# A change to a kernel

A Trainium2 kernel in raw Bass. Each change is traced through the code before it is run; then its result is given, and at the end why.

## The inputs

The reference program's inputs, by name, type and shape:

~~~text
x: float32 [4, 512, 128]
ctx_1024: float32 [4, 77, 128]
L0_attn_Wq: float32 [128, 128]
L0_attn_Wk: float32 [128, 128]
L0_attn_Wv: float32 [128, 128]
L0_attn_Wo: float32 [128, 128]
L0_xattn_Wq: float32 [128, 128]
L0_xattn_bq: float32 [128]
L0_xattn_Wk: float32 [128, 128]
L0_xattn_bk: float32 [128]
L0_xattn_Wv: float32 [128, 128]
L0_xattn_bv: float32 [128]
L0_xattn_Wo: float32 [128, 128]
L0_xattn_bo: float32 [128]
L0_ffn_gate_w: float32 [8, 128]
L0_ffn_w1: float32 [8, 128, 256]
L0_ffn_w2: float32 [8, 256, 128]
L0_ffn_w3: float32 [8, 128, 256]
L1_attn_Wq: float32 [128, 128]
L1_attn_Wk: float32 [128, 128]
L1_attn_Wv: float32 [128, 128]
L1_attn_Wo: float32 [128, 128]
L1_attn_bo: float32 [128]
L1_attn_proj: float32 [16, 32, 8]
L1_xattn_ln_gamma: float32 [128]
L1_xattn_ln_beta: float32 [128]
L1_xattn_w_q: float32 [128, 1024]
L1_xattn_w_kv: float32 [128, 2048]
L1_xattn_w_out: float32 [1024, 128]
L1_xattn_b_out: float32 [128]
L1_xattn_gate: float32 [1]
L1_ffn_scores: float32 [512, 8]
L1_ffn_expert_weights: float32 [512, 2]
L1_ffn_expert_indices: int32 [512, 2]
L1_ffn_w1: float32 [8, 128, 512]
L1_ffn_w2: float32 [8, 512, 128]
L1_ffn_bias: float32 [128]
L2_attn_Wq: float32 [1024, 128]
L2_attn_Wk: float32 [1024, 128]
L2_attn_Wv: float32 [1024, 128]
L2_attn_pre_proj: float32 [16, 16]
L2_attn_post_proj: float32 [16, 16]
L2_attn_mem_k: float32 [16, 64, 64]
L2_attn_mem_v: float32 [16, 64, 64]
L2_attn_Wout: float32 [128, 1024]
L2_attn_bout: float32 [128]
L2_xattn_w_q: float32 [128, 128]
L2_xattn_b_q: float32 [128]
L2_xattn_w_k: float32 [128, 128]
L2_xattn_b_k: float32 [128]
L2_xattn_w_v: float32 [128, 128]
L2_xattn_b_v: float32 [128]
L2_xattn_w_o: float32 [128, 128]
L2_xattn_b_o: float32 [128]
L2_ffn_wr: float32 [128, 8]
L2_ffn_br: float32 [8]
L2_ffn_w1: float32 [8, 128, 512]
L2_ffn_b1: float32 [8, 512]
L2_ffn_w2: float32 [8, 512, 128]
L2_ffn_b2: float32 [8, 128]
L3_attn_Wq: float32 [128, 128]
L3_attn_bq: float32 [128]
L3_attn_Wk: float32 [128, 128]
L3_attn_bk: float32 [128]
L3_attn_Wv: float32 [128, 128]
L3_attn_bv: float32 [128]
L3_attn_Wo: float32 [128, 128]
L3_attn_bo: float32 [128]
L3_attn_prior_lambda: float32 []
L3_xattn_Wq: float32 [128, 128]
L3_xattn_Wk: float32 [128, 128]
L3_xattn_Wv: float32 [128, 128]
L3_xattn_Wo: float32 [128, 128]
L3_xattn_bo: float32 [128]
L3_ffn_router_w: float32 [8, 128]
L3_ffn_experts_bias: float32 [8]
L3_ffn_w1: float32 [8, 128, 256]
L3_ffn_w3: float32 [8, 128, 256]
L3_ffn_w2: float32 [8, 256, 128]
L3_ffn_sw1: float32 [1, 128, 256]
L3_ffn_sw3: float32 [1, 128, 256]
L3_ffn_sw2: float32 [1, 256, 128]
~~~

## The kernel

This version passes the check below. Parts that the changes do not touch are left out, as marked.

~~~python
from contextlib import ExitStack
import numpy as np
import concourse.bass as bass
from concourse import mybir
F32 = mybir.dt.float32
I32 = mybir.dt.int32
ALU = mybir.AluOpType
ACT = mybir.ActivationFunctionType
AX = mybir.AxisListType.X
P = 128
D = 128
B = 4
S = 512
NT = S // P
NH = 16
SC = 77
E = 8
BANK = 512
# ... lines 19 to 21 left out
def columns(*pieces):
    at, out = 0, {}
# ... lines 24 to 31 left out
FAVOR, NFAVOR = columns(("wq", D), ("wk", D), ("wv", D), ("wo", D), ("proj", 32), ("blk", D * 4), ("blkh", NH * 4))
ATT64, NATT64 = columns(("wq", 1024), ("wk", 1024), ("wv", 1024), ("wo", 1024), ("bq", 8), ("bk", 8),
                        ("gamma", D), ("beta", D), ("gate", 1))
TALK, NTALK = columns(("wq", 1024), ("wk", 1024), ("wv", 1024), ("wo", 1024), ("memk", 512), ("memv", 1024),
# ... lines 36 to 43 left out
ROWS, NROWS = columns(("zero", D), ("x0_bv", D), ("x0_bo", D), ("a1_bo", D), ("x1_bo", D), ("f1_b", D), ("a2_bo", D),
# ... lines 45 to 47 left out
class Core:
    def row(self, name, at=0, n=None):
        c, w = ROWS[name]
        return self.rows[0:1, c + at:c + at + (w if n is None else n)]
    def const(self, name):
        c, w = CONST[name]
        return self.consts[:, c:c + w]
class Chain:
    def __init__(self, engine, sem):
        self.engine, self.sem, self.n = engine, sem, 0
    def done(self, ins):
        ins.then_inc(self.sem, 1)
        self.n += 1
    def wait(self):
        self.engine.wait_ge(self.sem, self.n)
class Step:
    def __init__(self, core, ctx, index, pieces):
        self.core, self.nc, self.ctx, self.index = core, core.nc, ctx, index
        self.pieces = pieces
# ... lines 67 to 69 left out
    def piece(self, name):
        c, w = self.pieces[name]
        return self.w[:, c:c + w]
    def sb(self, name, shape, dt=F32):
        return self.ctx.enter_context(self.nc.sbuf_tensor(f"{name}_{self.index}", shape, dt))
    def ps(self, name, shape):
        return self.ctx.enter_context(self.nc.psum_tensor(f"{name}_{self.index}", shape, F32))
    def sem(self, name):
        s = self.ctx.enter_context(self.nc.semaphore(f"{name}_{self.index}", num=FIRST_SEM + len(self.sems)))
        self.sems.append(s)
        return s
    def end_pass(self):
        nums = sorted(s.num for s in self.sems)
        assert nums == list(range(nums[0], nums[-1] + 1)), nums
        self.nc.all_engine_barrier(sems_to_clear=range(nums[0], nums[-1] + 1))
def begin(core, index, step):
    nc = core.nc
    with nc.Block() as block:
        @block.sync
        def _(sp):
            k = core.order.index(index)
            if k + 1 < len(core.order):
                nxt = core.order[k + 1]
                sp.dma_start(core.arena[nxt % 2][:, 0:WIDTHS[nxt]], core.packed[nxt]).then_inc(core.arrived[nxt % 2], 16)
            sp.wait_ge(core.arrived[index % 2], 16 * (k // 2 + 1))
class Norm:
    def __init__(self, st, affine=False):
        self.st, self.affine = st, affine
        self.xnT = st.sb("xnT", [P, S])
# ... lines 99 to 101 left out
        self.turned = st.sem("ln_turned")
# ... lines 103 to 105 left out
        core = self.st.core
# ... lines 107 to 114 left out
    def normalise(self, dve, chain, src):
        core = self.st.core
        dve.wait_ge(self.rstd_ready, self.round)
        for t in range(NT):
            chain.done(dve.tensor_scalar(core.xn[:, t, :], src[:, t, :], core.ln_mv[:, t, 0:1], core.ln_rstd[:, t:t + 1],
                                         ALU.subtract, ALU.mult))
# ... lines 121 to 136 left out
        core = self.st.core
# ... lines 138 to 149 left out
def normalise_first(core, name):
    with ExitStack() as ctx:
        st = Step(core, ctx, name, {})
        norm = Norm(st)
        done = st.sem("dve_done")
        with core.nc.Block() as block:
            @block.vector
            def _(dve):
                chain = Chain(dve, done)
                norm.statistics(dve, chain, core.X[:, 0])
                norm.normalise(dve, chain, core.X[:, 0])
            @block.gpsimd
            def _(pool):
                norm.gpsimd(pool)
        st.end_pass()
def self_attention(core, index, pieces, rows, rope):
    nc = core.nc
    dh = 8
    scale = float(dh) ** -0.5
    NU = NH * NT
    width = [P * (t + 1) if rope else S for t in range(NT)]
    TURN, KEEP, WEIGH = 4, 4, 8
    NSC, NPR, NPT = 3, 6, 6
    with ExitStack() as ctx:
        st = Step(core, ctx, index, pieces)
        norm = Norm(st)
        QT, KT, VT = st.sb("QT", [P, S]), st.sb("KT", [P, S]), st.sb("VT", [P, S])
        KM = st.sb("KM", [P, NH, S])
# ... lines 178 to 181 left out
        sc = st.sb("sc", [P, NSC, S])
        pr = st.sb("pr", [P, NPR, S])
        PTs = st.sb("PTs", [P, NPT, S])
        low = st.sb("low", [P, NU])
        den, rden = st.sb("den", [P, NH, NT]), st.sb("rden", [P, NH, NT])
        O, OT = st.sb("O", [P, NT, D]), st.sb("OT", [P, S])
        ps_s = st.ps("ps_s", [P, 3, BANK])
        ps_t = st.ps("ps_t", [P, 3, BANK])
        ps_o = st.ps("ps_o", [P, BANK])
# ... lines 191 to 194 left out
        scored, shifted = st.sem("scored"), st.sem("shifted")
        exped, turned, kept_a, kept_v, weighted = (st.sem(n) for n in ("exped", "turned", "kept_a", "kept_v", "weighted"))
        o_ready, o_turned, oT_ready, out_made, v_turned, v_ready = (st.sem(n) for n in (
            "o_ready", "o_turned", "oT_ready", "out_made", "v_turned", "v_ready"))
        ident = core.const("ident")
# ... lines 200 to 202 left out
        else:
            addend_v = addend
            with nc.Block() as block:
                @block.vector
                def _(dve):
                    gauss = st.piece("gauss").rearrange("p (t s) -> p t s", t=NT)
                    for t in range(NT):
                        dve.tensor_scalar(addend[:, t, :], gauss[:, t, :], st.piece("lam"), -1.0, ALU.mult, ALU.mult)
        def kept(engine, u):
            engine.wait_ge(kept_v if u % 2 else kept_a, u // 2 + 1)
        with nc.Fori(0, B) as b:
            with nc.Block() as block:
                @block.gpsimd
                def _(pool):
                    norm.gpsimd(pool)
                @block.tensor
                def _(pe):
# ... lines 220 to 231 left out
                    for step in range(NU + WEIGH):
# ... lines 233 to 242 left out
                        if 0 <= u < NU:
                            t = u % NT
                            pe.wait_ge(exped, u + 1)
# ... lines 246 to 249 left out
                            ins.then_inc(turned, 1)
                        u = step - WEIGH
                        if u >= 0:
# ... lines 253 to 260 left out
                            ins.then_inc(weighted, 1)
                    for t in range(NT):
                        pe.wait_ge(o_ready, t + 1)
                        ins = pe.transpose(ps_m[:, t * P:(t + 1) * P], O[:, t, :], ident)
                    ins.then_inc(o_turned, 1)
                    pe.wait_ge(oT_ready, 1)
# ... lines 267 to 269 left out
                    ins.then_inc(out_made, 1)
                @block.scalar
                def _(act):
                    norm.scalar(act, ps_m)
                    dest = (raw[:, 0, :], raw[:, 1, :]) if rope else (QT[:], KT[:])
                    for n, i in enumerate((1, 0)):
                        act.wait_ge(qkv_made, n + 1)
                        act.activation(dest[i], ps_s[:, i, :], ACT.Identity, bias=st.piece(("bq", "bk")[i])).then_inc(qkv_kept, 1)
                    act.wait_ge(qkv_made, 3)
                    act.activation(VT[:], ps_s[:, 2, :], ACT.Identity, bias=st.piece("bv")).then_inc(qkv_kept, 1)
                    for step in range(NU + KEEP):
                        u = step
                        if u < NU:
                            h, t = divmod(u, NT)
                            act.wait_ge(shifted, u + 1)
                            if u >= NPR:
                                act.wait_ge(turned, u - NPR + 1)
                            act.activation(pr[:, u % NPR, 0:width[t]], sc[:, u % NSC, 0:width[t]], ACT.Exp,
                                           bias=low[:, u:u + 1], scale=-1.0, accum_out=den[:, h, t:t + 1]).then_inc(exped, 1)
                        u = step - KEEP
                        if u >= 0 and u % 2 == 0:
                            act.wait_ge(turned, u + 1)
                            if u >= NPT:
                                act.wait_ge(weighted, u - NPT + 1)
                            n = width[u % NT]
                            act.activation(PTs[:, u % NPT, 0:n], ps_t[:, u % 3, 0:n], ACT.Copy).then_inc(kept_a, 1)
                    act.wait_ge(o_turned, 1)
                    act.activation(OT[:], ps_m[:], ACT.Copy).then_inc(oT_ready, 1)
                @block.vector
                def _(dve):
                    chain = Chain(dve, dve_done)
                    if rope:
                        for n, i in enumerate((1, 0)):
                            dve.wait_ge(qkv_kept, n + 1)
                            chain.done(dve.tensor_tensor((QT, KT)[i][:], raw[:, i, :], st.piece("cos"), ALU.mult))
                            dve.wait_ge(swapped, n + 1)
                            chain.done(dve.tensor_tensor(rot[:, i, :], ps_t[:, i, :], st.piece("sin"), ALU.mult))
                        chain.wait()
                        chain.done(dve.tensor_tensor(KT[:], KT[:], rot[:, 1, :], ALU.add))
                        dve.tensor_tensor(QT[:], QT[:], rot[:, 0, :], ALU.add).then_inc(keys_ready, 1)
                        chain.wait()
                    else:
                        dve.wait_ge(qkv_kept, 2)
                    def mask_keys(h):
                        dve.tensor_scalar(KM[:, h, :], KT[:], core.const("head8")[:, h:h + 1], -scale, ALU.mult,
                                          ALU.mult).then_inc(keys_ready, 1)
                    mask_keys(0)
                    mask_keys(1)
                    dve.wait_ge(v_turned, 1)
                    dve.tensor_copy(Vt[:].rearrange("p t d -> p (t d)"), ps_m[:]).then_inc(v_ready, 1)
                    for step in range(NU + KEEP):
                        u = step
                        if u < NU:
                            h, t = divmod(u, NT)
                            if t == 0 and h + 2 < NH:
                                mask_keys(h + 2)
                            dve.wait_ge(scored, u + 1)
                            if u >= NSC:
                                dve.wait_ge(exped, u - NSC + 1)
                            dve.tensor_tensor_reduce(sc[:, u % NSC, 0:width[t]], ps_s[:, u % 3, 0:width[t]],
                                                     addend_v[:, t, 0:width[t]], 1.0, BIG, ALU.add, ALU.min,
                                                     low[:, u:u + 1]).then_inc(shifted, 1)
                        u = step - KEEP
                        if u >= 0 and u % 2 == 1:
                            dve.wait_ge(turned, u + 1)
                            if u >= NPT:
                                dve.wait_ge(weighted, u - NPT + 1)
                            n = width[u % NT]
                            dve.tensor_copy(PTs[:, u % NPT, 0:n], ps_t[:, u % 3, 0:n]).then_inc(kept_v, 1)
                        if step == NU - 8:
                            norm.next_statistics(dve, chain, b)
                        if step == NU - 4:
                            norm.next_normalise(dve, chain, b)
                    dve.wait_ge(exped, NU)
                    chain.done(dve.reciprocal(rden[:].rearrange("p h t -> p (h t)"), den[:].rearrange("p h t -> p (h t)")))
                    chain.wait()
                    dve.wait_ge(weighted, NU)
                    ov = O[:].rearrange("p t (h d) -> p t h d", h=NH)
                    pv = ps_o[:].rearrange("p (t h d) -> p t h d", t=NT, h=NH)
                    for t in range(NT):
                        dve.tensor_tensor(ov[:, t], pv[:, t], rden[:, :, t].unsqueeze(2).to_broadcast([P, NH, dh]),
                                          ALU.mult).then_inc(o_ready, 1)
                    dve.wait_ge(out_made, 1)
                    x = core.X[:, b].rearrange("p t d -> p (t d)")
                    dve.tensor_tensor(x, ps_s[:, 0, :], x, ALU.add)
            st.end_pass()
def cross_attention(core, index, pieces, rows, dh):
    nc = core.nc
# ... lines 358 to 399 stand in the diff
                def _(pool):
# ... lines 401 to 562 stand in the diff
    gated = "w3" in pieces
    NE = pieces["w1"][1] // (256 if gated else 512)
    H = pieces["w1"][1] // NE
    NK = H // P
    given = routing == "given"
    passes = 1 if given else B
    picks = {"softmax2": 2, "top2softmax": 2, "argmax": 1, "given": 0}[routing]
    with ExitStack() as ctx:
        st = Step(core, ctx, index, pieces)
        norm = Norm(st)
        hT = st.sb("hT", [P, 2, NK, S])
        act_h = st.sb("act_h", [P, 2, S])
        logit = st.sb("logit", [P, NT, 15])
        top = st.sb("top", [P, NT, 8])
        hit = st.sb("hit", [P, NT, 15])
        e_x = st.sb("e_x", [P, NT, E])
        small = st.sb("small", [P, 3, NT])
        cw = st.sb("cw", [P, NT, NE])
        idx = st.sb("idx", [P, NT, 2])
        cw2 = st.sb("cw2", [P, NT, E])
        ps_r = st.ps("ps_r", [P, BANK])
        ps_a = st.ps("ps_a", [P, 2, BANK])
        ps_g = st.ps("ps_g", [P, 2, BANK])
        ps_y = st.ps("ps_y", [P, 2, BANK])
        dve_done = st.sem("dve_done")
        routed, lx_ready, ex_ready, up_made, act_made, hid_ready, down_made, added = (st.sem(n) for n in (
            "routed", "lx_ready", "ex_ready", "up_made", "act_made", "hid_ready", "down_made", "added"))
        begin(core, index, st)
        def w_up(name, e, k):
            c, _ = pieces[name]
            return st.w[:, c + (e * NK + k) * P:c + (e * NK + k + 1) * P]
        with nc.Fori(0, passes) as b:
            with nc.Block() as block:
                @block.gpsimd
                def _(pool):
                    norm.gpsimd(pool, 0 if given else 1)
                @block.tensor
                def _(pe):
                    norm.tensor(pe, ps_r)
                    pe.wait_ge(norm.xnT_ready, 1)
                    if not given:
                        c, _ = pieces["router"]
                        for t in range(NT):
                            bias = {"argmax": "f2_br", "top2softmax": "f3_br"}.get(routing)
                            ins = pe.matmul(ps_r[:, t * E:(t + 1) * E], norm.xnT[:, t * P:(t + 1) * P], st.w[:, c:c + E],
                                            start=True, stop=bias is None)
                            if bias:
                                ins = pe.matmul(ps_r[:, t * E:(t + 1) * E], core.ones[:, :], core.row(bias), start=False, stop=True)
                        ins.then_inc(routed, 1)
                    def up(e, k):
# ... lines 613 to 615 left out
                        ins = pe.matmul(ps_a[:, i % 2, :], w_up("w1", e, k), norm.xnT[:], start=True, stop=True)
                        if gated:
                            ins = pe.matmul(ps_g[:, i % 2, :], w_up("w3", e, k), norm.xnT[:], start=True, stop=True)
                        ins.then_inc(up_made, 1)
                    def down(e):
                        pe.wait_ge(hid_ready, (e + 1) * NK)
                        if e >= 2:
                            pe.wait_ge(added, NT * (e - 1))
# ... lines 624 to 638 left out
                def _(act):
                    norm.scalar(act, ps_r)
                    if routing in ("softmax2", "top2softmax"):
                        act.wait_ge(lx_ready, 1)
                        act.activation(e_x[:], e_x[:], ACT.Exp).then_inc(ex_ready, 1)
                    for e in range(NE):
                        for k in range(NK):
                            i = e * NK + k
                            act.wait_ge(up_made, i + 1)
                            if gated:
                                if i >= 2:
                                    act.wait_ge(hid_ready, i - 1)
                                act.activation(act_h[:, i % 2, :], ps_a[:, i % 2, :], ACT.Silu).then_inc(act_made, 1)
                            else:
                                if e >= 2:
                                    act.wait_ge(down_made, e - 1)
                                bias = st.piece("b1")[:, i:i + 1] if "b1" in pieces else 0.0
                                act.activation(hT[:, e % 2, k, :], ps_a[:, i % 2, :], ACT.Gelu, bias=bias).then_inc(hid_ready, 1)
                @block.vector
                def _(dve):
# ... lines 659 to 661 left out
                    if given:
                        wt = st.piece("weights").rearrange("p (t k) -> p t k", t=NT)
                        chain.done(dve.tensor_copy(idx[:], core.indices[:]))
                        chain.wait()
# ... lines 666 to 668 left out
                        chain.wait()
                        chain.done(dve.tensor_tensor(cw[:], cw[:], cw2[:], ALU.add))
                        chain.wait()
# ... lines 672 to 742 left out
        if given:
            with nc.Block() as block:
                @block.tensor
                def _(pe):
                    pe.matmul(ps_r[:, 0:D], core.ones[:, :], core.row("f1_b"), start=True, stop=True).then_inc(routed, 1)
                @block.vector
                def _(dve):
                    dve.wait_ge(routed, 1)
                    x = core.X[:].rearrange("p b t d -> p (b t) d")
                    dve.tensor_tensor(x, ps_r[:, 0:D].unsqueeze(1).to_broadcast([P, B * NT, D]), x, ALU.add)
# ... lines 753 to 755 left out
def favor_attention(core, index):
    nc = core.nc
    pieces = FAVOR
    dh, M = 8, 32
# ... lines 760 to 762 left out
    with ExitStack() as ctx:
        st = Step(core, ctx, index, pieces)
        norm = Norm(st)
# ... lines 766 to 772 left out
        mx, cc = st.sb("mx", [P, 2, NT, NH]), st.sb("cc", [P, 2, NT, NH])
        phT = st.sb("phT", [P, 2, NF, P])
        KV = st.sb("KV", [P, NF, D + NH])
        rden = st.sb("rden", [P, NT, NH])
        O, OT = st.sb("O", [P, NT, D]), st.sb("OT", [P, S])
# ... lines 778 to 780 left out
        ps_t = st.ps("ps_t", [P, BANK])
        ps_o = st.ps("ps_o", [P, 2, BANK])
# ... lines 783 to 785 left out
        shifted, exped, phi_ready, kv_made, kv_kept, kv_ready = (st.sem(n) for n in (
            "shifted", "exped", "phi_ready", "kv_made", "kv_kept", "kv_ready"))
        q_turned, qT_ready, weighted, o_ready, o_turned, oT_ready, out_made = (st.sem(n) for n in (
            "q_turned", "qT_ready", "weighted", "o_ready", "o_turned", "oT_ready", "out_made"))
        ident = core.const("ident")
        begin(core, index, st)
        with nc.Block() as block:
            @block.vector
            def _(dve):
                for h in range(NH):
                    dve.tensor_scalar(proj[:, h, :], st.piece("proj"), core.const("head8")[:, h:h + 1], None, ALU.mult)
                for t in range(NT):
                    dve.memset(V1[:, t, D:D + 1], 1.0)
        with nc.Fori(0, B) as b:
            with nc.Block() as block:
                @block.gpsimd
                def _(pool):
                    norm.gpsimd(pool)
                @block.tensor
                def _(pe):
# ... lines 806 to 859 left out
                def _(act):
                    norm.scalar(act, ps_t)
                    scale = float(dh) ** -0.5
# ... lines 863 to 883 left out
                def _(dve):
                    chain = Chain(dve, dve_done)
                    dve.wait_ge(n_made, 1)
                    def shift(u):
                        i, t = divmod(u, NT)
                        dve.wait_ge(f_made, u + 1)
                        f = ps_f[:, u % 2, :].rearrange("p (h m) -> p h m", h=NH)
                        chain.done(dve.tensor_reduce(mx[:, i, t, :], f, AX, ALU.max))
                        chain.wait()
                        chain.done(dve.scalar_tensor_tensor(cc[:, i, t, :], ps_n[:, u * NH:(u + 1) * NH], 0.5, mx[:, i, t, :],
                                                            ALU.mult, ALU.add))
                        chain.wait()
                        if u >= 2:
                            dve.wait_ge(exped, u - 1)
                        dve.tensor_tensor(sh[:, u % 2, :].rearrange("p (h m) -> p h m", h=NH), f,
                                          cc[:, i, t, :].unsqueeze(2).to_broadcast([P, NH, M]), ALU.subtract).then_inc(shifted, 1)
# ... lines 900 to 930 left out
def talking_attention(core, index):
    nc = core.nc
    pieces = TALK
    dh, NM, TOP = 64, 64, 64
    NJ = NH * dh // P
    Q = 64
    R = 8
# ... lines 938 to 940 left out
    scale = float(dh) ** -0.5
    ROUNDS = TOP // 8
    STEPS = 1 + ROUNDS + ROUNDS - 1 + 1
    NDT = 5
# ... lines 945 to 954 left out
    with ExitStack() as ctx:
        st = Step(core, ctx, index, pieces)
        norm = Norm(st)
        QB = st.sb("QB", [P, 2, NJ, 2, Q])
        KT = st.sb("KT", [P, NJ, S])
        spare = core.arena[(index + 1) % 2][:, NATT8:ARENA]
        V = spare[:, 0:NT * NJ * P].rearrange("p (t n) -> p t n", t=NT)
        W = spare[:, NT * NJ * P:NT * NJ * P + 2 * (NM + S)].rearrange("p (a n) -> p a n", a=2)
        S1 = spare[:, NT * NJ * P + 2 * (NM + S):NT * NJ * P + 4 * (NM + S)].rearrange("p (a n) -> p a n", a=2)
        at = NT * NJ * P + 4 * (NM + S)
        post = spare[:, at:at + 4 * P].rearrange("p (a n) -> p a n", a=4)
        OT = spare[:, at + 4 * P:at + 4 * P + NJ * Q].rearrange("p (j s) -> p j s", j=NJ)
# ... lines 967 to 970 left out
        top = st.sb("top", [P, 4, ROUNDS, 8])
        nb = st.sb("nb", [P, 4])
        den, rden = st.sb("den", [P, 2]), st.sb("rden", [P, 4])
        AT = st.sb("AT", [P, NC, NH, Q])
        ps_t = st.ps("ps_t", [P, 2, BANK])
        ps_m = st.ps("ps_m", [P, 2, BANK])
        ps_c = st.ps("ps_c", [P, 2, BANK])
        ps_o = st.ps("ps_o", [P, BANK])
        ps_x = st.ps("ps_x", [P, BANK])
        dve_done = st.sem("dve_done")
        made, kept, qk_made, st_kept, turned, s_kept, mixed, m_kept = (st.sem(n) for n in (
            "made", "kept", "qk_made", "st_kept", "turned", "s_kept", "mixed", "m_kept"))
        step = (st.sem("step_even"), st.sem("step_odd"))
        nb_ready, exped, chosen, cleared, post_ready, back, at_kept = (st.sem(n) for n in (
            "nb_ready", "exped", "chosen", "cleared", "post_ready", "back", "at_kept"))
        weighted, oT_ready, out_made, added, q_made, q_kept = (st.sem(n) for n in (
            "weighted", "oT_ready", "out_made", "added", "q_made", "q_kept"))
        ident = core.const("ident")
# ... lines 989 to 995 left out
            def _(dve):
                dve.memset(QB[:], 0.0)
# ... lines 998 to 1078 left out
                    def turn(g):
                        q, k = divmod(g, NG)
                        cs = chunks(q)
                        pe.wait_ge(st_kept, st_before(q + 1))
                        if g >= 1:
                            pe.wait_ge(s_kept, 2 * g)
                        for c in cs:
                            r = rows_of(q, c)
                            out = ps_t[:, 1, 0:NM] if c == NT else ps_t[:, 0, c * P:c * P + r]
                            ins = pe.transpose(out, ST[0:r, q % 2, c, k].rearrange("p h r -> p (h r)"), ident[0:r, 0:r])
                        ins.then_inc(turned, 1)
# ... lines 1090 to 1300 left out
    core = Core()
    core.nc = nc
    core.order = list(SUBLAYERS)
    core.packed = {i: ins[f"w{i}"] for i in core.order}
    with ExitStack() as ctx:
        def sb(name, shape, dt=F32):
            return ctx.enter_context(nc.sbuf_tensor(name, shape, dt))
        core.X = sb("X", [P, B, NT, D])
        core.ln_stats, core.ln_mv = sb("ln_stats", [P, NT, 6]), sb("ln_mv", [P, NT, 2])
        core.ln_var, core.ln_rstd = sb("ln_var", [P, NT]), sb("ln_rstd", [P, NT])
        core.xn = sb("xn", [P, NT, D])
        core.consts = sb("consts", [P, NCONST])
        core.rows = sb("rows", [1, NROWS])
        core.ones = sb("ones", [1, P])
        core.ctxT = sb("ctxT", [P, B, SC])
        core.indices = sb("indices", [P, NT, 2], I32)
        core.arena = [sb("arena_even", [P, ARENA]), sb("arena_odd", [P, ARENA])]
        core.arrived = [ctx.enter_context(nc.semaphore("arrived_even")), ctx.enter_context(nc.semaphore("arrived_odd"))]
# ... lines 1319 to 1322 left out
            def _(sp):
                first = core.order[0]
                sp.dma_start(core.X[:].rearrange("p b t d -> p (b t d)"), ins["x"]).then_inc(loaded, 16)
                sp.dma_start(core.consts[:], ins["consts"]).then_inc(loaded, 16)
                sp.dma_start(core.arena[first % 2][:, 0:WIDTHS[first]], core.packed[first]).then_inc(core.arrived[first % 2], 16)
                sp.dma_start(core.rows[:], ins["rows"]).then_inc(loaded, 16)
                sp.dma_start(core.ctxT[:].rearrange("p b s -> p (b s)"), ins["ctxT"]).then_inc(loaded, 16)
                sp.dma_start(core.indices[:].rearrange("p t k -> p (t k)"), ins["indices"]).then_inc(loaded, 16)
                sp.wait_ge(loaded, 5 * 16)
            @block.vector
            def _(dve):
                dve.memset(core.ones[:], 1.0)
# ... lines 1335 to 1339 left out
            def _(sp):
                sp.dma_start(out, core.X[:].rearrange("p b t d -> p (b t d)")).then_inc(stored, 16)
                sp.wait_ge(stored, 16)
# ... lines 1343 to 1390 left out
    for period, weight, sigma in ((1.0, 0.8, 0.5), (30.0, 0.4, 2.0)):
# ... lines 1392 to 1399 left out
    def att(prefix, names, bq=None, bk=None, bv=None):
# ... lines 1401 to 1416 left out
    ins = {
        "w0": _pack(SELF_ROPE, {**att("L0_attn_", cap), **rope}),
        "w1": _pack(ATT8, att("L0_xattn_", cap, "bq", "bk")),
        "w2": _pack(FF0, {"w1": up(a["L0_ffn_w1"]), "w3": up(a["L0_ffn_w3"]), "w2": down(a["L0_ffn_w2"]),
                          "router": a["L0_ffn_gate_w"].T}),
        "w3": _pack(FAVOR, {**att("L1_attn_", cap), "proj": a["L1_attn_proj"].transpose(0, 2, 1).reshape(P, 32),
# ... lines 1423 to 1429 left out
                           "wo": tiles(a["L2_attn_Wout"].T),
# ... lines 1431 to 1442 left out
    rows = np.zeros((1, NROWS), np.float32)
# ... lines 1444 to 1458 left out
    ins = {k: nc.dram_tensor(f"{k}_dram", v.shape, mybir.dt.from_np(v.dtype), kind="ExternalInput").ap()
           for k, v in used.items()}
# ... lines 1461 to 1464 left out
~~~

## The check

Each version is built for the chip and then run in the instruction-level simulator with its race detector on. The run must end, and the outputs must be finite and agree with the reference within bounds. A version can fail by a data race, a semaphore race, a deadlock, NaN or inf, wrong values, a read of memory that it has not written, or a refusal by the build. The simulator fills memory that was never written with NaN and refuses most reads of bytes that still belong to an earlier tile.

## Change 1, to the kernel above

~~~diff
--- before.py
+++ after.py
@@ -358,42 +358,95 @@
     NJ = NH * dh // P
     scale = float(dh) ** -0.5
     wide = dh == 64
-    G = 4
+    G, HU = 4, NH // 2
+    NU = 2 * NT
+    NB = 2
+    n_v = min(BANK, NJ * P)
+    NV = NJ * P // n_v
     head_mask = "head64" if wide else "head8"
+    def turns_o(u):
+        return wide or u % 2 == 1
+    program = []
+    for r in range(NU + 4):
+        for kind, u in (("scores", r), ("out", r - 4), ("turn", r - 1), ("turn_o", r - 3), ("weigh", r - 2)):
+            if 0 <= u < NU and (kind != "out" or u % 2 == 1) and (kind != "turn_o" or turns_o(u)):
+                program.append((kind, u))
+    uses = [(kind, u, g) for kind, u in program if kind in ("out", "turn", "turn_o") for g in range(2 if kind == "turn" else 1)]
+    use_no = {use: n for n, use in enumerate(uses)}
     with ExitStack() as ctx:
         st = Step(core, ctx, index, pieces)
         norm = Norm(st, affine=wide)
-        cT = st.sb("cT", [P, SC])
         QT = st.sb("QT", [P, NJ, S])
-        KM = st.sb("KM", [P, NH, SC])
-        V = st.sb("V", [SC, NJ * P])
-        sc = st.sb("sc", [P, 2, NH, SC])
-        pr = st.sb("pr", [P, 2, NH, SC])
-        PTs = st.sb("PTs", [SC, 2, NH, P])
-        mx, den, rden = st.sb("mx", [P, NT, NH]), st.sb("den", [P, NT, NH]), st.sb("rden", [P, NT, NH])
-        O, OT = st.sb("O", [P, 2, NJ * P]), st.sb("OT", [P, 2, NJ, P])
+        KM = st.sb("KM", [P, B, NH, SC])
+        V = st.sb("V", [SC, B, NJ * P])
+        sc = st.sb("sc", [P, 2, HU, SC])
+        pr = st.sb("pr", [P, 3, HU, SC])
+        PTs = st.sb("PTs", [SC, 3, HU, P])
+        mx, den, rden = (st.sb(n, [P, NU, HU]) for n in ("mx", "den", "rden"))
+        O, OT = st.sb("O", [P, 4, HU * dh]), st.sb("OT", [P, 2, NJ, P])
         gate = st.sb("gate", [P, 1])
         ps_s = st.ps("ps_s", [P, 4, BANK])
-        ps_t = st.ps("ps_t", [P, 2, BANK])
+        ps_t = st.ps("ps_t", [P, NB, BANK])
         ps_o = st.ps("ps_o", [P, 2, BANK])
         dve_done = st.sem("dve_done")
-        ctx_ready, q_made, q_kept, k_made, k_kept, v_made, v_kept = (st.sem(n) for n in (
-            "ctx_ready", "q_made", "q_kept", "k_made", "k_kept", "v_made", "v_kept"))
-        scored, shifted, exped, summed, turned, kept = (st.sem(n) for n in (
-            "scored", "shifted", "exped", "summed", "turned", "kept"))
+        k_made, k_kept, v_made, v_kept = (st.sem(n) for n in ("k_made", "k_kept", "v_made", "v_kept"))
+        q_made, q_kept_a, q_kept_v = (st.sem(n) for n in ("q_made", "q_kept_a", "q_kept_v"))
+        scored, shifted, exped, summed, turned, kept_a, kept_v = (st.sem(n) for n in (
+            "scored", "shifted", "exped", "summed", "turned", "kept_a", "kept_v"))
         weighted, o_ready, o_turned, oT_ready, out_made, added = (st.sem(n) for n in (
             "weighted", "o_ready", "o_turned", "oT_ready", "out_made", "added"))
         ident = core.const("ident")
         begin(core, index, st)
-        if wide:
-            with nc.Block() as block:
-                @block.scalar
-                def _(act):
-                    act.activation(gate[:], st.piece("gate"), ACT.Tanh)
         def weight(name, j):
             c, _ = pieces[name]
             return st.w[:, c + j * P:c + (j + 1) * P]
-        NO = max(1, NJ // 4)
+        with nc.Block() as block:
+            @block.tensor
+            def _(pe):
+                for j in range(NJ):
+                    if j >= NB:
+                        pe.wait_ge(k_kept, (j - NB + 1) * (NH // NJ))
+                    pe.matmul(ps_t[:, j % NB, 0:B * SC], weight("wk", j), core.ctxT[:].rearrange("p b s -> p (b s)"),
+                              start=True, stop=True).then_inc(k_made, 1)
+                c, _ = pieces["wv"]
+                for i in range(B * NV):
+                    b, j = divmod(i, NV)
+                    if i >= 4:
+                        pe.wait_ge(v_kept, i - 3)
+                    pe.matmul(ps_s[0:SC, i % 4, 0:n_v], core.ctxT[:, b], st.w[:, c + j * n_v:c + (j + 1) * n_v], start=True, stop=False)
+                    pe.matmul(ps_s[0:SC, i % 4, 0:n_v], core.ones[:, 0:SC], core.row(rows["bv"], j * n_v, n_v),
+                              start=False, stop=True).then_inc(v_made, 1)
+            @block.scalar
+            def _(act):
+                if wide:
+                    act.activation(gate[:], st.piece("gate"), ACT.Tanh)
+                for i in range(B * NV):
+                    b, j = divmod(i, NV)
+                    act.wait_ge(v_made, i + 1)
+                    act.activation(V[:, b, j * n_v:(j + 1) * n_v], ps_s[0:SC, i % 4, 0:n_v], ACT.Copy).then_inc(v_kept, 1)
+            @block.vector
+            def _(dve):
+                for j in range(NJ):
+                    dve.wait_ge(k_made, j + 1)
+                    for h in range(j * (NH // NJ), (j + 1) * (NH // NJ)):
+                        dve.tensor_scalar(KM[:, :, h, :], ps_t[:, j % NB, 0:B * SC].rearrange("p (b s) -> p b s", b=B),
+                                          st.piece("bk")[:, j:j + 1], core.const(head_mask)[:, h:h + 1],
+                                          ALU.add, ALU.mult).then_inc(k_kept, 1)
+        st.end_pass()
+        def freed(engine, n):
+            kind, u, g = uses[n]
+            if kind == "turn":
+                engine.wait_ge((kept_a, kept_v)[g], u + 1)
+            elif kind == "turn_o":
+                engine.wait_ge(oT_ready, turns_before(u) + 1)
+            else:
+                engine.wait_ge(added, u // 2 + 1)
+        def turns_before(u):
+            return u if wide else u // 2
+        def bank_s(u):
+            return ps_s[:, 2 * (u % 2):2 * (u % 2) + 2, 0:G * SC].rearrange("p g (h s) -> p g h s", h=G)
+        def outputs(u):
+            return ps_o[:, u % 2, 0:HU * dh]
         with nc.Fori(0, B) as b:
             with nc.Block() as block:
                 @block.gpsimd
@@ -401,162 +454,150 @@
                     norm.gpsimd(pool, 2 if wide else 1)
                 @block.tensor
                 def _(pe):
-                    pe.wait_ge(ctx_ready, 1)
-                    for j in range(NJ):
-                        if j >= 2:
-                            pe.wait_ge(k_kept, (j - 1) * (NH // NJ))
-                        pe.matmul(ps_o[:, j % 2, 0:SC], weight("wk", j), cT[:], start=True, stop=True).then_inc(k_made, 1)
-                    n = min(BANK, NJ * P)
-                    c, _ = pieces["wv"]
-                    for j in range(NJ * P // n):
-                        pe.matmul(ps_s[0:SC, j, 0:n], cT[:], st.w[:, c + j * n:c + (j + 1) * n], start=True, stop=False)
-                        pe.matmul(ps_s[0:SC, j, 0:n], core.ones[:, 0:SC], core.row(rows["bv"], j * n, n),
-                                  start=False, stop=True).then_inc(v_made, 1)
                     norm.tensor(pe, ps_t[:, 0, :])
                     pe.wait_ge(norm.xnT_ready, 1)
                     for j in range(NJ):
-                        if j >= 2:
-                            pe.wait_ge(q_kept, j - 1)
-                        pe.matmul(ps_s[:, 2 + j % 2, :], weight("wq", j), norm.xnT[:], start=True, stop=True).then_inc(q_made, 1)
-                    pe.wait_ge(k_kept, NH)
-                    pe.wait_ge(v_kept, NJ * P // n)
-                    pe.wait_ge(q_kept, NJ)
-                    def scores(t):
-                        if t >= 1:
-                            pe.wait_ge(shifted, t)
-                        for g in range(NH // G):
+                        if j >= 4:
+                            pe.wait_ge((q_kept_a, q_kept_v)[j % 2], (j - 4) // 2 + 1)
+                        pe.matmul(ps_s[:, j % 4, :], weight("wq", j), norm.xnT[:], start=True, stop=True).then_inc(q_made, 1)
+                    pe.wait_ge(q_kept_a, (NJ + 1) // 2)
+                    if wide:
+                        pe.wait_ge(q_kept_v, NJ // 2)
+                    def bank(kind, u, g=0):
+                        n = use_no[kind, u, g]
+                        if n >= NB:
+                            freed(pe, n - NB)
+                        return n % NB
+                    for kind, u in program:
+                        t, half = divmod(u, 2)
+                        if kind == "scores":
+                            if u >= 2:
+                                pe.wait_ge(shifted, u - 1)
+                            for g in range(2):
+                                h0 = half * HU + g * G
+                                at = 2 * (u % 2) + g
+                                if wide:
+                                    for h in range(h0, h0 + G):
+                                        ins = pe.matmul(ps_s[:, at, (h % G) * SC:(h % G + 1) * SC], QT[:, h // 2, t * P:(t + 1) * P],
+                                                        KM[:, b, h, :], start=True, stop=True)
+                                else:
+                                    ins = pe.matmul(ps_s[:, at, 0:G * SC], QT[:, 0, t * P:(t + 1) * P],
+                                                    KM[:, b, h0:h0 + G, :].rearrange("p h s -> p (h s)"), start=True, stop=True)
+                            ins.then_inc(scored, 1)
+                        elif kind == "turn":
+                            pe.wait_ge(exped, u + 1)
+                            for g in range(2):
+                                at = bank("turn", u, g)
+                                for h in range(G):
+                                    ins = pe.transpose(ps_t[0:SC, at, h * P:(h + 1) * P], pr[:, u % 3, g * G + h, :], ident)
+                                ins.then_inc(turned, 1)
+                        elif kind == "weigh":
+                            pe.wait_ge(kept_a, u + 1)
+                            pe.wait_ge(kept_v, u + 1)
+                            if u >= 2:
+                                pe.wait_ge(o_ready, u - 1)
+                            for h in range(HU):
+                                at = (half * HU + h) * dh
+                                ins = pe.matmul(outputs(u)[:, h * dh:(h + 1) * dh], PTs[:, u % 3, h, :],
+                                                V[:, b, at:at + dh], start=True, stop=True)
+                            ins.then_inc(weighted, 1)
+                        elif kind == "turn_o":
+                            pe.wait_ge(o_ready, u + 1)
+                            at = bank("turn_o", u)
                             if wide:
-                                for h in range(g * G, (g + 1) * G):
-                                    ins = pe.matmul(ps_s[:, g, (h % G) * SC:(h % G + 1) * SC], QT[:, h // 2, t * P:(t + 1) * P],
-                                                    KM[:, h, :], start=True, stop=True)
+                                for j in range(4):
+                                    ins = pe.transpose(ps_t[:, at, j * P:(j + 1) * P], O[:, u % 4, j * P:(j + 1) * P], ident)
                             else:
-                                ins = pe.matmul(ps_s[:, g, 0:G * SC], QT[:, 0, t * P:(t + 1) * P],
-                                                KM[:, g * G:(g + 1) * G, :].rearrange("p h s -> p (h s)"), start=True, stop=True)
-                        ins.then_inc(scored, 1)
-                    def turn(t):
-                        pe.wait_ge(exped, t + 1)
-                        for g in range(NH // G):
-                            i = t * 4 + g
-                            if i >= 2:
-                                pe.wait_ge(kept, i - 1)
-                            for h in range(g * G, (g + 1) * G):
-                                ins = pe.transpose(ps_t[0:SC, i % 2, (h % G) * P:(h % G + 1) * P], pr[:, t % 2, h, :], ident)
-                            ins.then_inc(turned, 1)
-                    def weigh(t):
-                        pe.wait_ge(kept, 4 * (t + 1))
-                        if t >= 1:
-                            pe.wait_ge(o_ready, t)
-                        for h in range(NH):
-                            at = h * dh
-                            ins = pe.matmul(ps_o[:, at // BANK, at % BANK:at % BANK + dh], PTs[:, t % 2, h, :],
-                                            V[:, at:at + dh], start=True, stop=True)
-                        ins.then_inc(weighted, 1)
-                    def project(t):
-                        pe.wait_ge(o_ready, t + 1)
-                        if t >= 1:
-                            pe.wait_ge(added, t)
-                        pe.wait_ge(kept, min(4 * (t + 2), 4 * NT))
-                        for g in range(NO):
-                            for j in range(g * 4, min((g + 1) * 4, NJ)):
-                                ins = pe.transpose(ps_t[:, g, (j % 4) * P:(j % 4 + 1) * P], O[:, t % 2, j * P:(j + 1) * P], ident)
-                        ins.then_inc(o_turned, 1)
-                        pe.wait_ge(oT_ready, t + 1)
-                        for j in range(NJ):
-                            pe.matmul(ps_t[:, 0, 0:D], OT[:, t % 2, j, :], weight("wo", j), start=(j == 0), stop=False)
-                        pe.matmul(ps_t[:, 0, 0:D], core.ones[:, :], core.row(rows["bo"]), start=False, stop=True).then_inc(out_made, 1)
-                    scores(0)
-                    for t in range(NT + 1):
-                        if t < NT:
-                            if t >= 2:
-                                pe.wait_ge(added, t - 1)
-                            turn(t)
-                            if t + 1 < NT:
-                                scores(t + 1)
-                            weigh(t)
-                        if t >= 1:
-                            if t < NT:
-                                pe.wait_ge(kept, 4 * (t + 1))
-                            project(t - 1)
+                                both = O[:, u % 4 - 1:u % 4 + 1, :].rearrange("p u n -> p (u n)")
+                                ins = pe.transpose(ps_t[:, at, 0:P], both, ident)
+                            ins.then_inc(o_turned, 1)
+                        else:
+                            at = bank("out", u)
+                            pe.wait_ge(oT_ready, turns_before(u) + 1)
+                            for j in range(NJ):
+                                pe.matmul(ps_t[:, at, 0:D], OT[:, t % 2, j, :], weight("wo", j), start=(j == 0), stop=False)
+                            pe.matmul(ps_t[:, at, 0:D], core.ones[:, :], core.row(rows["bo"]), start=False, stop=True).then_inc(out_made, 1)
                 @block.scalar
                 def _(act):
-                    act.activation(cT[:], core.ctxT[:, b], ACT.Copy).then_inc(ctx_ready, 1)
-                    n = min(BANK, NJ * P)
-                    for j in range(NJ * P // n):
-                        act.wait_ge(v_made, j + 1)
-                        act.activation(V[:, j * n:(j + 1) * n], ps_s[0:SC, j, 0:n], ACT.Copy).then_inc(v_kept, 1)
                     norm.scalar(act, ps_t[:, 0, :])
-                    for j in range(NJ):
+                    for j in range(0, NJ, 2):
                         act.wait_ge(q_made, j + 1)
-                        act.activation(QT[:, j, :], ps_s[:, 2 + j % 2, :], ACT.Identity, bias=st.piece("bq")[:, j:j + 1]).then_inc(q_kept, 1)
-                    for t in range(NT + 1):
-                        if t < NT:
-                            act.wait_ge(shifted, t + 1)
-                            if t >= 2:
-                                act.wait_ge(turned, 4 * (t - 1))
-                                act.wait_ge(summed, t - 1)
-                            act.activation(pr[:, t % 2], sc[:, t % 2], ACT.Exp, scale=scale).then_inc(exped, 1)
-                            for g in range(NH // G):
-                                act.wait_ge(turned, 4 * t + g + 1)
-                                if t >= 2:
-                                    act.wait_ge(weighted, t - 1)
-                                act.activation(PTs[:, t % 2, g * G:(g + 1) * G, :].rearrange("p h s -> p (h s)"),
-                                               ps_t[0:SC, (4 * t + g) % 2, :], ACT.Copy).then_inc(kept, 1)
-                        if t >= 1:
-                            act.wait_ge(o_turned, t)
-                            for g in range(NO):
-                                m = min(4, NJ)
-                                ins = act.activation(OT[:, (t - 1) % 2, g * 4:g * 4 + m, :].rearrange("p j s -> p (j s)"),
-                                                     ps_t[:, g, 0:m * P], ACT.Copy)
-                            ins.then_inc(oT_ready, 1)
+                        act.activation(QT[:, j, :], ps_s[:, j % 4, :], ACT.Identity, bias=st.piece("bq")[:, j:j + 1]).then_inc(q_kept_a, 1)
+                    for r in range(NU + 4):
+                        u = r - 1
+                        if 0 <= u < NU:
+                            act.wait_ge(turned, 2 * u + 1)
+                            if u >= 3:
+                                act.wait_ge(weighted, u - 2)
+                            act.activation(PTs[:, u % 3, 0:G, :].rearrange("p h s -> p (h s)"),
+                                           ps_t[0:SC, use_no["turn", u, 0] % NB, :], ACT.Copy).then_inc(kept_a, 1)
+                        u = r
+                        if u < NU:
+                            act.wait_ge(shifted, u + 1)
+                            if u >= 3:
+                                act.wait_ge(turned, 2 * (u - 2))
+                                act.wait_ge(summed, u - 2)
+                            act.activation(pr[:, u % 3], sc[:, u % 2], ACT.Exp, scale=scale).then_inc(exped, 1)
+                        u = r - 3
+                        if 0 <= u < NU and turns_o(u):
+                            act.wait_ge(o_turned, turns_before(u) + 1)
+                            if u // 2 >= 2:
+                                act.wait_ge(out_made, u // 2 - 1)
+                            m = 4 if wide else 1
+                            j = (u % 2) * 4 if wide else 0
+                            act.activation(OT[:, (u // 2) % 2, j:j + m, :].rearrange("p j s -> p (j s)"),
+                                           ps_t[:, use_no["turn_o", u, 0] % NB, 0:m * P], ACT.Copy).then_inc(oT_ready, 1)
                 @block.vector
                 def _(dve):
                     chain = Chain(dve, dve_done)
-                    for j in range(NJ):
-                        dve.wait_ge(k_made, j + 1)
-                        for h in range(j * (NH // NJ), (j + 1) * (NH // NJ)):
-                            dve.tensor_scalar(KM[:, h, :], ps_o[:, j % 2, 0:SC], st.piece("bk")[:, j:j + 1],
-                                              core.const(head_mask)[:, h:h + 1], ALU.add, ALU.mult).then_inc(k_kept, 1)
                     if wide:
                         norm.second(dve, chain)
-                    def shift(t):
-                        dve.wait_ge(scored, t + 1)
-                        v = ps_s[:, :, 0:G * SC].rearrange("p g (h s) -> p g h s", h=G)
-                        chain.done(dve.tensor_reduce(mx[:, t, :].rearrange("p (g h) -> p g h", g=NH // G), v, AX, ALU.max))
-                        chain.wait()
-                        if t >= 2:
-                            dve.wait_ge(exped, t - 1)
-                        top = mx[:, t, :].rearrange("p (g h) -> p g h", g=NH // G).unsqueeze(3).to_broadcast([P, NH // G, G, SC])
-                        dve.tensor_tensor(sc[:, t % 2].rearrange("p (g h) s -> p g h s", g=NH // G), v, top,
-                                          ALU.subtract).then_inc(shifted, 1)
-                    def normalise(t):
-                        dve.wait_ge(exped, t + 1)
-                        dve.tensor_reduce(den[:, t, :], pr[:, t % 2], AX, ALU.add).then_inc(summed, 1)
-                        dve.wait_ge(summed, t + 1)
-                        chain.done(dve.reciprocal(rden[:, t, :], den[:, t, :]))
-                        chain.wait()
-                        dve.wait_ge(weighted, t + 1)
-                        if t >= 2:
-                            dve.wait_ge(o_turned, t - 1)
-                        src = ps_o[:].rearrange("p c n -> p (c n)")[:, 0:NJ * P].rearrange("p (h d) -> p h d", h=NH)
-                        dve.tensor_tensor(O[:, t % 2].rearrange("p (h d) -> p h d", h=NH), src,
-                                          rden[:, t, :].unsqueeze(2).to_broadcast([P, NH, dh]), ALU.mult).then_inc(o_ready, 1)
-                    shift(0)
-                    for t in range(NT + 1):
-                        if t + 1 < NT:
-                            shift(t + 1)
-                        if t < NT:
-                            normalise(t)
-                        if t == 1:
+                    for j in range(1, NJ, 2):
+                        dve.wait_ge(q_made, j + 1)
+                        dve.tensor_scalar(QT[:, j, :], ps_s[:, j % 4, :], st.piece("bq")[:, j:j + 1], None, ALU.add).then_inc(q_kept_v, 1)
+                    for r in range(NU + 4):
+                        u = r
+                        if u < NU:
+                            dve.wait_ge(scored, u + 1)
+                            top = mx[:, u, :].rearrange("p (g h) -> p g h", g=2)
+                            chain.done(dve.tensor_reduce(top, bank_s(u), AX, ALU.max))
+                            chain.wait()
+                            if u >= 2:
+                                dve.wait_ge(exped, u - 1)
+                            dve.tensor_tensor(sc[:, u % 2].rearrange("p (g h) s -> p g h s", g=2), bank_s(u),
+                                              top.unsqueeze(3).to_broadcast([P, 2, G, SC]), ALU.subtract).then_inc(shifted, 1)
+                        u = r - 4
+                        if 0 <= u < NU and u % 2 == 1:
+                            x = core.X[:, b, u // 2, :]
+                            at = use_no["out", u, 0] % NB
+                            dve.wait_ge(out_made, u // 2 + 1)
+                            if wide:
+                                dve.scalar_tensor_tensor(x, ps_t[:, at, 0:D], gate[:], x, ALU.mult, ALU.add).then_inc(added, 1)
+                            else:
+                                dve.tensor_tensor(x, ps_t[:, at, 0:D], x, ALU.add).then_inc(added, 1)
+                        u = r - 1
+                        if 0 <= u < NU:
+                            dve.wait_ge(turned, 2 * u + 2)
+                            if u >= 3:
+                                dve.wait_ge(weighted, u - 2)
+                            dve.tensor_copy(PTs[:, u % 3, G:HU, :].rearrange("p h s -> p (h s)"),
+                                            ps_t[0:SC, use_no["turn", u, 1] % NB, :]).then_inc(kept_v, 1)
+                            dve.tensor_reduce(den[:, u, :], pr[:, u % 3], AX, ALU.add).then_inc(summed, 1)
+                        u = r - 2
+                        if 0 <= u < NU:
+                            dve.wait_ge(summed, u + 1)
+                            chain.done(dve.reciprocal(rden[:, u, :], den[:, u, :]))
+                            chain.wait()
+                            dve.wait_ge(weighted, u + 1)
+                            if u >= 4:
+                                dve.wait_ge(o_turned, u - 3 if wide else (u - 4) // 2 + 1)
+                            dve.tensor_tensor(O[:, u % 4, :].rearrange("p (h d) -> p h d", h=HU),
+                                              outputs(u).rearrange("p (h d) -> p h d", h=HU),
+                                              rden[:, u, :].unsqueeze(2).to_broadcast([P, HU, dh]), ALU.mult).then_inc(o_ready, 1)
+                        if r == 3:
                             norm.next_statistics(dve, chain, b)
-                        if t == 2:
+                        if r == 5:
                             norm.next_normalise(dve, chain, b)
-                        if t >= 1:
-                            x = core.X[:, b, t - 1, :]
-                            dve.wait_ge(out_made, t)
-                            if wide:
-                                dve.scalar_tensor_tensor(x, ps_t[:, 0, 0:D], gate[:], x, ALU.mult, ALU.add).then_inc(added, 1)
-                            else:
-                                dve.tensor_tensor(x, ps_t[:, 0, 0:D], x, ALU.add).then_inc(added, 1)
             st.end_pass()
 def feed_forward(core, index, pieces, routing):
     nc = core.nc
~~~

### Trace

1. The diff, hunk by hunk.
   - Header: half-tile units `HU = 8`, `NU = 8`, `NB = 2`, and a static `program` of PE work with a table `use_no` of ps_t bank uses.
   - Buffers: cT goes. KM and V gain a B axis. sc, pr, PTs, O and mx/den/rden are recut in halves with 2, 3, 3, 4 and 8 slots. ps_t stays at 2 banks.
   - Semaphores: ctx_ready goes, and q_kept and kept split into `_a` and `_v`.
   - A setup Block before the loop makes K and V for all batches and the gate, then calls `st.end_pass()`.
   - PE loop: q over four ps_s banks, then the `program`.
   - ACT and DVE loops: `range(NU + 4)` with staggered stages.

2. Setup, K. `pe.matmul(ps_t[:, j % NB, 0:B * SC], ...)` writes 308 fp32, inside a 512-column bank. Wide case (NJ=8, two heads per j): j=2 waits `k_kept` 2, which is both readers of j=0. j=7 waits 12, which is j=0..5. Narrow: one j and 16 reads. DVE writes `KM[:, :, h, :]`, shape [P,4,77], from the view "p (b s) -> p b s". Shapes agree. One PSUM input and two fp32 pointer scalars are used. Closed by `(j - NB + 1) * (NH // NJ)`.

3. Setup, V. Wide: n_v=512, NV=2, eight groups. i=4 (b=2, j=0) waits `v_kept` 1 and reuses bank 0. i=7 waits 4 and reuses bank 3. Narrow: n_v=128, four groups, no wait. Output rows are SC=77 from lhsT `core.ctxT[:, b]`, and V is [77, B, ...]. The start=True matmul and the start=False bias matmul are adjacent in one bank. K uses ps_t and V uses ps_s, so no bank is shared.

4. Does the extra `end_pass` clear anything still needed? It clears the step's semaphores after the Block. The `arrived` semaphores are core-wide and belong to no step, so the prefetch DMA is untouched. No norm instruction is issued in setup. In the loop nothing waits on k_made, k_kept, v_made or v_kept, so clearing them leaves no orphan wait. The barrier also orders gate, KM and V before their loop reads. The removed `ctx_ready` wait goes with cT.

5. Q phase. PE writes ps_s bank j%4. j=4 waits q_kept_a 1 (j=0), j=5 waits q_kept_v 1 (j=1), j=6 waits a 2, j=7 waits v 2. Then a 4 and v 4 are required before scores. Narrow: a 1, with no v. ACT takes even j and DVE odd j, in different banks. `tensor_scalar(..., None, ALU.add)` has the same form as the proj instruction in favor.

6. ps_s in scores. u uses banks 2(u%2) and 2(u%2)+1. u=2 waits shifted 1, so shift(0) has ended; u=7 waits 6, so shift(5) has ended. DVE then reads only the other pair. Closed by `pe.wait_ge(shifted, u - 1)`.

7. ps_t uses, wide. turn0: n0,1; turn1: 2,3; turn2: 4,5; turn_o0: 6; turn3: 7,8; turn_o1: 9; out1: 10; turn4: 11,12; turn_o2: 13; turn5: 14,15; turn_o3: 16; out3: 17; and at the end turn7: 21,22; turn_o5: 23; out5: 24; turn_o6: 25; turn_o7: 26; out7: 27. Does each bank wait for its own last reader? `freed(pe, n - NB)` names n-2, the same parity. n8 waits oT_ready 1 (n6), n12 waits added 1 (n10), n26 waits added 3 (n24), n27 waits oT_ready 7 (n25). ACT and DVE read `use_no[...] % NB`, the same table. n0 and n1 do not wait; bank 0 was last used by norm, and turn0 needs exped 1, which follows scores, QT and xnT_ready.

8. ps_t uses, narrow. turn3: 6,7; turn_o1: 8; out1: 9; turn4: 10,11; last turn_o7: 22; out7: 23. n11 waits added 1, n22 waits oT_ready 3 (turn_o5, n20), n23 waits added 3. `turns_before(u)` = u//2 gives 0,1,2,3 for u=1,3,5,7, matching one oT_ready per pair.

9. Can the engines cycle? In round 5 PE issues scores5 (shifted 4, done in DVE round 3), then out1 (kept_v 4 from DVE round 4; oT_ready 2 wide or 1 narrow from ACT round 4). turn4 needs exped 5 from ACT round 4. Its g=1 needs added 1, from DVE round 5. Would DVE reach that add before waiting for turned 10? Its round 5 order is shift(5), the add, then the copy; shift(5) needs scored 6, already issued, and exped 4. So the add comes first. ACT round 5 begins with turned 9, which is g=0 and precedes the added wait. turn_o2 needs kept_a 5 (the first item of ACT round 5) and o_ready 3 (DVE round 4). weigh3 needs kept 4 on both and o_ready 2. No cycle.

10. Last rounds. Round 8: turn7, turn_o5, weigh6. Round 9: out5, turn_o6, weigh7, where DVE normalises u=7. Round 10: turn_o7 needs o_ready 8 (DVE round 9) and added 3 (also DVE round 9, before it). Round 11: out7 needs oT_ready 8 wide or 4 narrow from ACT round 10. `range(NU + 4)` reaches r=11 on all three, and DVE's add for u=7 falls there.

11. SBUF slots. sc: shift(u) waits exped u-1, so exp(u-2) is done. pr: exp(3) waits turned 2 and summed 1, covering both readers of unit 0. PTs: both writers at u=3 wait weighted 1. O, wide: u=4 waits o_turned 1; narrow: u=4 and u=5 both wait 1, which is turn_o1 and covers slots 0 and 1, and u=6 waits 2. OT: u//2=2 waits out_made 1, so out for t=0 has read slot 0. ps_o: weigh(u) waits o_ready u-1, so bank u%2 has been read.

12. Is `den` read from a complete pr without an exped wait on DVE? `dve.wait_ge(turned, 2 * u + 2)` comes from a PE transpose issued after PE waited exped u+1, so the order is transitive. The reciprocal waits summed u+1 while reduce(u+1) may already be issued; all these increments come from the one strict-FIFO VectorE queue, so a later one cannot stand in for an earlier one. kept_a, kept_v, q_kept_a and q_kept_v each have one incrementing engine.

13. Values. Narrow: the `both` slice is 0:2 for u=1 and 2:4 for u=3, giving 16 heads × 8 = 128 columns in head order. Wide: half 0 holds O columns 0..511 and OT j 0..3; half 1 holds j 4..7. V column `(half * HU + h) * dh` and QT chunk h//2 fit. The max is per head and exp carries `scale`, as before.

14. Next-batch normalisation moves to r=3 and r=5. core.xn is overwritten at r=5, after DVE has seen scored 6, which follows PE's reads in `norm.tensor`. Those helpers' bodies are left out.

15. Space. PSUM is 4+2+2 = 8 banks, full and legal. The wide SBUF buffers that change plus QT go from 78,196 to 93,472 bytes per partition, about 15 KB more. ARENA, NROWS and NCONST are not all printed, so the total cannot be formed. PE now reads `V[:, b, at:at + dh]` at a runtime b; the printed code indexes X by b on DVE, and register use on PE is not settled by the printed lines. Both remain small risks.

16. Weighing. No fault follows from the printed lines. The riskiest access is turn4's second bank, reused after out1, which could race or cycle; `freed(pe, n - NB)` orders it, and DVE's placing of the add before the copy keeps it live. The residual doubt is SBUF space and runtime-indexed PE operands. The forecast is a pass.

Verdict before the run: it passes the check (chance of passing: 85 in 100).

### Result

The version passed the check.

## Why change 1 passed

A near version failed with a data race:

~~~text
PsumBankConflict: PSUM bank conflict (core 0): DVE READ(ps_o_1) and the earlier PE WRITE(ps_o_1) both use PSUM bank 7, partitions 0-31, and nothing orders them: the earlier instruction is PE instruction #1695 and engine DVE is only synchronized with PE instructions through #1680.
Prior Instruction I-1825 :  PE Matmult out=[dt.float32@ps_o_1_set+96:[[512, 128], [1, 8]]] in=[dt.float32@V_1_set:R[PE_tmp_1823][[512, 77], [1, 8]], dt.float32@PTs_1_set+1536:[[3072, 77], [1, 128]]] start_tensor_calc=True stop_tensor_calc=True tile_size=(128, 128) tile_position=(0, 0) 
[cut]
~~~

From that version to this one (the hunks that bear on the fault; 2 others are left out):

~~~diff
--- before.py
+++ after.py
@@ -361,5 +361,5 @@
     G, HU = 4, NH // 2
     NU = 2 * NT
-    NB = 2 if wide else 3
+    NB = 2
     n_v = min(BANK, NJ * P)
     NV = NJ * P // n_v
@@ -388,5 +388,5 @@
         ps_s = st.ps("ps_s", [P, 4, BANK])
         ps_t = st.ps("ps_t", [P, NB, BANK])
-        ps_o = st.ps("ps_o", [P, 2 if wide else 1, BANK])
+        ps_o = st.ps("ps_o", [P, 2, BANK])
         dve_done = st.sem("dve_done")
         k_made, k_kept, v_made, v_kept = (st.sem(n) for n in ("k_made", "k_kept", "v_made", "v_kept"))
@@ -447,6 +447,5 @@
             return ps_s[:, 2 * (u % 2):2 * (u % 2) + 2, 0:G * SC].rearrange("p g (h s) -> p g h s", h=G)
         def outputs(u):
-            return ps_o[:, u % 2, :] if wide else ps_o[:, 0, (u % 4) * HU * dh:(u % 4 + 1) * HU * dh]
-        n_o = 2 if wide else 4
+            return ps_o[:, u % 2, 0:HU * dh]
         with nc.Fori(0, B) as b:
             with nc.Block() as block:
@@ -496,6 +495,6 @@
                             pe.wait_ge(kept_a, u + 1)
                             pe.wait_ge(kept_v, u + 1)
-                            if u >= n_o:
-                                pe.wait_ge(o_ready, u - n_o + 1)
+                            if u >= 2:
+                                pe.wait_ge(o_ready, u - 1)
                             for h in range(HU):
                                 at = (half * HU + h) * dh
~~~

The easiest place to break was `ps_o`: PE weighs unit u+1 while DVE may still be multiplying unit u. In the passing version `outputs(u)` is `ps_o[:, u % 2, 0:HU * dh]`, so neighbouring units use different banks. `pe.wait_ge(o_ready, u - 1)` makes weigh(2) wait for DVE's read of unit 0 before it writes that bank again.

The near version, for the narrow step, kept four 64-column slots in one bank, and `if u >= n_o` with `n_o = 4` left units 0 to 3 without a wait. The message fits. `ps_s` had 4 banks and `ps_t` 3, so `ps_o_1` was bank 7. The write at +96 is 64 + 4·8, which is slot 1, head 4. `PTs` +1536 is 1024 + 4·128, again slot 1, head 4. Only u=1 fits both. The DVE read is not quoted; likely it is unit 0's multiply, which `weighted` 1 releases while weigh(1) runs.

The deciding rule is in the message and in the Trainium skill's PSUM page: engines must be ordered per bank and 32-partition quadrant, and disjoint columns do not help. Setting `NB = 2` for both widths frees the bank: 4+2+2 = 8.

On a chip. No chip run of this version is shown, and a pass in the simulator leaves that open.

The trace in hindsight. The forecast was right. Step 11 decided it: "weigh(u) waits o_ready u-1, so bank u%2 has been read". Step 16 ranked `ps_t` as riskiest; the near version's run broke in `ps_o`.

Step 10 is false for the narrow case: "turn_o7 needs o_ready 8 (DVE round 9) and added 3". There n22 waits oT_ready 3; out7, n23, waits added 3. Narrow also has no "turn_o6".

Step 15 is false: "from 78,196 to 93,472 bytes" omits mx, den and rden, 768 bytes each time. The totals are 78,964 and 94,240; the growth, 15,276, stands.

Step 14 rested on left-out helpers and step 15 left space and PE's runtime index open. The pass settles these for the check.

To carry over. When matmul outputs for several pipeline units are packed into one PSUM bank on the same partitions and another engine reads each unit before the later ones are written, check that PE's write of the next unit waits for the other engine's read of the previous one, since separate columns do not separate them. Count such waits by the banks the units rotate over, not by column slots.
